# A change to a kernel

A Trainium2 kernel in raw Bass. Each change is traced through the code before it is run; then its result is given, and at the end why.

## The inputs

The reference program's inputs, by name, type and shape:

~~~text
x: float32 [100000, 32]
src: int32 [25000]
dst: int32 [25000]
edge_attr_10: float32 [25000, 10]
edge_attr_3: float32 [25000, 3]
edge_weight: float32 [25000]
L0_gnn_W1: float32 [10, 16]
L0_gnn_W2: float32 [16, 896]
L1_gnn_Wq: float32 [4, 32, 32]
L1_gnn_Wk: float32 [4, 32, 32]
L1_gnn_Wv: float32 [4, 32, 32]
L1_gnn_Wout: float32 [32, 32]
~~~

## The kernel

This version passes the check below. Parts that the changes do not touch are left out, as marked.

~~~python
import numpy as np
import concourse.bass as bass
from concourse import mybir
from contextlib import ExitStack
F32 = mybir.dt.float32
I32 = mybir.dt.int32
BF16 = mybir.dt.bfloat16
F16 = mybir.dt.float16
ALU = mybir.AluOpType
ACT = mybir.ActivationFunctionType
AX = mybir.AxisListType.X
P = 128
FEAT = 32
EMB = 10
HID = 16
MOUT = 8
HEADS = 4
# ... lines 18 to 23 left out
def build_gnn(nc, x, src, dst, attr10, attr3, weight, W1, W2, Wq, Wk, Wv, Wout, out):
    N = x.shape[0]
    E = src.shape[0]
    GA = 7
    T = -(-E // P)
    T = -(-T // (4 * GA)) * (4 * GA)
    TAIL = E - (P - 1) * T
    NG = T // GA
    SC = 4 * MOUT
    VU = 2 * MOUT
    OG = 3 * MOUT
    OUTS = 2 * OG
# ... lines 36 to 38 left out
    UNITS = 5
    KU = SLOTS * VU
    TACT = 3
# ... lines 42 to 46 left out
    ND = NG
    DLAST = RPP - (ND - 1) * DR
    DREM = N - P * RPP
    assert 0 < TAIL <= T and NG % 2 == 0 and GA % 2 == 1 and NCH % 2 == 1 and T % GA == 0 and 0 < DLAST < DR and DREM <= P and HEADS == 4
    assert N <= 4 * 25600 and UNITS * GA == CH * NCH
    HALF = T // 2
# ... lines 53 to 69 stand in the diff
            return ctx.enter_context(nc.sbuf_tensor(name, shape, dt))
        def pb(name, cols=512):
            return ctx.enter_context(nc.psum_tensor(name, [P, cols], F32))
        def sem(name):
            return ctx.enter_context(nc.semaphore(name))
# ... lines 75 to 82 left out
        ridx = sb("sum_row_index", [P, T], I32)
# ... lines 84 to 87 left out
        same = sb("same", [P, T + 1])
# ... lines 89 to 105 left out
        h1d = part(h1d_area, 0, T, FEAT)
        at = 0
# ... lines 108 to 126 left out
        at = 2 * GA * HID * OG
        msgT = part(h1d_area, at, FEAT, GA + 1)
        at += FEAT * (GA + 1)
# ... lines 130 to 135 stand in the diff
        embB = sb("emb_of_group", [P, GA, EMB])
        embT = sb("embT", [GA * EMB, P])
# ... lines 138 to 144 left out
        seg_b = part(area_a, 2 * HEADS * T, HEADS, T)
        seg_m = part(area_a, 3 * HEADS * T, HEADS, T)
        at = HEADS * T
        hprod = part(area_a, at, GA, HEADS, FEAT)
        at += GA * HEADS * FEAT
        c1s = part(area_a, at, 2, GA, FEAT)
        at += 2 * GA * FEAT
        q1s = part(area_a, at, 2, GA, FEAT)
        at += 2 * GA * FEAT
        rowsT = part(area_a, at, 2, 2, P)
        at += 4 * P
        assert at <= 4 * HEADS * T
        at = 0
        zbuf = part(run_flat, at, 2, GA, P)
        at += 2 * GA * P
        zT = part(run_flat, at, 2, GA, P)
# ... lines 161 to 172 left out
        yflagT = sameT
        vb = sb("src_everywhere", [P, CT * P])
        steps = sb("steps", [P, CT * P], F16)
        below = sb("below", [P, 4, T], BF16)
        dhi = sb("dst_steps_high", [P, T], F16)
        dlo = sb("dst_steps_low", [P, T], F16)
# ... lines 179 to 186 stand in the diff
        dstat = sb("dstat", [P, 4, DR])
        ident = sb("ident", [P, P])
        identb = sb("identb", [P, P], BF16)
        eps = sb("eps", [P, 1])
# ... lines 191 to 195 left out
        ust = sb("ust", [P, FEAT])
        stat = sb("stat", [P, 4, NR])
        stat_b = sb("stat_b", [P, 2, 4, GA])
        stat_d = sb("stat_d", [P, 4, T])
        share = sb("share", [P, 2, HEADS, GA])
# ... lines 201 to 210 left out
        at = 0
# ... lines 212 to 242 left out
        at = 0
# ... lines 244 to 263 left out
        assert at <= 2 * GA * HID * OG
        small = pb("small")
        turn = [pb("turnA"), pb("turnB")]
# ... lines 267 to 273 stand in the diff
        s_src = sem("src_loaded")
        s_prev = sem("dst_before_loaded")
# ... lines 276 to 342 left out
        s_carT = sem("carries_scanned")
        s_car = sem("carries_ready")
# ... lines 345 to 351 stand in the diff
        s_cnt = sem("counts_ready")
        s_ridx = sem("sum_rows_found")
# ... lines 354 to 357 left out
        s_h1d = sem("dst_h_ready")
        s_bc = sem("src_centred")
# ... lines 360 to 365 stand in the diff
        s_qfree = sem("query_read")
        s_sm = sem("max_subtracted")
# ... lines 368 to 388 left out
        def cols(ap, g, n=GA):
            return ap[:, g * n:(g + 1) * n] if isinstance(g, int) else ap[:, bass.ds(g * n, n)]
        def past(g, n):
            return not isinstance(g, int) or g > n
        def fits(g):
            return not isinstance(g, int) or g < NG
# ... lines 395 to 406 left out
        def _(sp):
            sp.wait_ge(s_pad, 1)
            edge_loads(sp, dst_i, dst, s_dst)
            edge_loads(sp, idx_s, src, s_src)
            sp.wait_ge(s_padf, 1)
# ... lines 412 to 415 left out
            sp.dma_start(edge_i[1:P, 0:1], border, allow_slow_non_contiguous=True).then_inc(s_borders, 16)
            border = dst[T:(P - 1) * T].rearrange("(p n) -> p n", n=T)[:, 0:1]
            sp.dma_start(edge_i[0:P - 2, 1:2], border, allow_slow_non_contiguous=True).then_inc(s_borders, 16)
# ... lines 419 to 423 left out
            sp.wait_ge(s_w2p, 1)
            for place, which in enumerate((0, 0, 1, 1, 2, 0)):
                rows = slice(place * VU, (place + 1) * VU)
                for u in range(2):
                    sp.dma_start(w_s[rows, u, :, :], w2s_part[u * VU:(u + 1) * VU, which]).then_inc(s_w2, 16)
                sp.dma_start(w_v[rows, :, :], w2v_part[:, which]).then_inc(s_w2, 16)
# ... lines 430 to 436 left out
            def load(d):
                n = rows_of(d)
                sp.dma_start(xin[:, 0:n, :].rearrange("p r f -> p (r f)"), slice_of(xrows, d, n)).then_inc(s_xl, 16)
                if n == DLAST:
                    sp.dma_start(xin[0:DREM, DLAST, :], x[P * RPP:N, :]).then_inc(s_xl, 16)
            def store(d):
                n = rows_of(d)
                sp.wait_ge(s_ddone, d + 1)
                sp.dma_start(slice_of(orows, d, n), xin[:, 0:n, :].rearrange("p r f -> p (r f)")).then_inc(s_dout, 16)
                if n == DLAST:
                    sp.dma_start(out[P * RPP:N, :], xin[0:DREM, DLAST, :]).then_inc(s_dout, 16)
            def reload(d):
                sp.wait_ge(s_dout, d * 16)
                load(d)
            def store_run(g):
                sp.wait_ge(s_runc, g + 1)
                sp.dma_start(cols(rs_rows, g), cols(run, g)).then_inc(s_rs, 16)
            load(0)
            sp.wait_ge(s_zero, 1)
            sp.dma_start(rs[NONE_ROW:NONE_ROW + 1, :], zero_row).then_inc(s_zeroD, 16)
            sp.wait_ge(s_srcS, 1)
# ... lines 458 to 493 stand in the diff
            nc.gpsimd.memset(ident[:], 0.0).then_inc(s_id0, 1)
            nc.gpsimd.iota(row_base[:], [[0, 1]], base=0, channel_multiplier=T).then_inc(s_base, 1)
            pool.wait_ge(s_id0, 1)
            nc.gpsimd.affine_select(out=ident[:], in_=ident[:], compare_op=ALU.not_equal, fill=1.0, base=0,
                                    pattern=[[-1, P]], channel_multiplier=1).then_inc(s_id, 1)
            pool.wait_ge(s_id, 1)
            nc.gpsimd.tensor_copy(identb[:], ident[:]).then_inc(s_id, 1)
# ... lines 501 to 509 left out
            pool.wait_ge(s_rs, 16 * NG)
# ... lines 511 to 514 left out
            nc.gpsimd.indirect_dma_start(
                rs, bass.IndirectOffsetOnAxis(ap=rowidx[:, 0:1], axis=0), fixrow[:], None
            ).then_inc(s_fixd, 16)
# ... lines 518 to 528 stand in the diff
                    pool.wait_ge(s_orow, t // GA + 1)
                nc.gpsimd.indirect_dma_start(
                    out, bass.IndirectOffsetOnAxis(ap=sidx[:, t:t + 1], axis=0), aggr[:, t, :], None,
# ... lines 532 to 540 left out
        def _(act):
# ... lines 542 to 560 left out
            nc.scalar.activation(length, length2, ACT.Sqrt).then_inc(s_vstd, 1)
            act.wait_ge(s_srcT, 1)
            nc.scalar.copy(src_turned, turn[1][0:HALF, 0:2 * P].rearrange("p (a e) -> p a e", a=2)).then_inc(s_srcS, 1)
            act.wait_ge(s_wT, 1)
            nc.scalar.copy(wqkvT, turn[0][0:FEAT, 0:3 * P].rearrange("p (a e) -> p a e", a=3)).then_inc(s_wTs, 1)
            act.wait_ge(s_gps, 1)
            nc.scalar.activation(gu[:, 0, :], sums[0:FEAT, 0:P], ACT.Copy, scale=float(FEAT) ** -0.5)
            nc.scalar.activation(gu[:, 1, :], sums[0:FEAT, P:2 * P], ACT.Copy,
                                 scale=1.0 / HEADS).then_inc(s_gsb, 1)
            act.wait_ge(s_gsb, 1)
            for t in range(4):
                rows = slice(t * FEAT, (t + 1) * FEAT)
                act.dma_start(gbd[rows, t, :], gu[:, 0, :]).then_inc(s_gbd, 16)
                act.dma_start(ust[rows, :], gu[:, 1, rows]).then_inc(s_gbd, 16)
            def square(n):
                act.wait_ge(s_cen, n + 1)
                nc.scalar.activation(sqr, cen, ACT.Square).then_inc(s_sq, 1)
                nc.scalar.activation(cen, cen, ACT.Relu).then_inc(s_pos, 1)
            def deviation(n):
                act.wait_ge(s_var, n + 1)
                nc.scalar.activation(stat[:, 2, :], stat[:, 1, :], ACT.Sqrt, bias=eps[:, 0:1],
                                     scale=1.0 / FEAT).then_inc(s_std, 1)
            def dense_square(d):
                act.wait_ge(s_dcen, d + 1)
                nc.scalar.activation(dsqr[:], dcen[:], ACT.Square).then_inc(s_dsq, 1)
            def dense_deviation(d):
                act.wait_ge(s_dvar, d + 1)
                nc.scalar.activation(dstat[:, 2, :], dstat[:, 1, :], ACT.Sqrt, bias=eps[:, 0:1],
                                     scale=1.0 / FEAT).then_inc(s_dstd, 1)
            def stage_emb(n):
                nc.scalar.copy(embB[:], cols(emb, n)).then_inc(s_embB, 1)
            def take_emb(n):
                act.wait_ge(s_embT, n + 1)
                nc.scalar.copy(embT[:], small[0:GA * EMB, 0:P]).then_inc(s_embS, 1)
            def hidden(n, b):
# ... lines 596 to 598 left out
                nc.scalar.activation(hid[:, b].rearrange("p t j -> p (t j)"), small[:, P:P + GA * HID], ACT.Relu,
                                     scale=2.0 ** 0.5 / (4 * EMB ** 0.5)).then_inc(s_hid, 1)
# ... lines 601 to 606 left out
            def turned(n, b, chunks):
                for c in chunks:
                    act.wait_ge(s_turn, n * NCH + (c + 1))
                    nc.scalar.copy(stackT[b][:, c * CH:(c + 1) * CH, :].rearrange("c u e -> c (u e)"),
                                   turn[(b + c) % 2][0:KU, :].bitcast(BF16)[:, 0:CH * P]).then_inc(s_turned, 1)
            def multiply(g, b):
# ... lines 613 to 615 left out
                bank = tens[(b + TACT) % 2][:, :].rearrange("p (a c) -> p a c", a=2)
# ... lines 617 to 628 left out
            def keep_run(g, b):
                act.wait_ge(s_run, g + 1)
                nc.scalar.copy(cols(run, g), runT[:, b, :, 1:].rearrange("p f t -> p t f")).then_inc(s_runc, 1)
# ... lines 632 to 644 left out
            def group(k, b):
                g = k * 2 + b
                next1, next2 = fits(g + 1), fits(g + 2)
                if next1:
                    first_parts(g + 1)
                if past(g, 0):
                    gates(g - 1)
                if next1:
                    second_parts(g + 1)
                    take_emb(g + 1)
                if next2:
                    stage_emb(g + 2)
                multiply(g, b)
                if next2:
                    square(g + 2)
                if b == 0:
                    dense_square(k)
                if next1:
                    hidden(g + 1, 1 - b)
                    turned(g + 1, 1 - b, range(2))
                if next2:
                    deviation(g + 2)
                if b == 0:
                    dense_deviation(k)
                if next1:
                    turned(g + 1, 1 - b, range(2, 3))
                if past(g, 0):
                    keep_run(g - 1, 1 - b)
                if next1:
                    turned(g + 1, 1 - b, range(3, 4))
                flags(g, b)
                if next1:
                    turned(g + 1, 1 - b, range(4, NCH))
            group(0, 0)
            act.wait_ge(s_free0, 1)
# ... lines 680 to 704 stand in the diff
                nc.scalar.activation(cols(run, half, T // 2), cols(h1d, half, T // 2), ACT.Square).then_inc(s_dq, 1)
            def dst_deviation(half):
                act.wait_ge(s_dv, half + 1)
                nc.scalar.activation(cols(stat_d[:, 2, :], half, T // 2), cols(stat_d[:, 1, :], half, T // 2),
                                     ACT.Sqrt, bias=eps[:, 0:1], scale=1.0 / FEAT).then_inc(s_dd, 1)
# ... lines 710 to 760 stand in the diff
            pe.wait_ge(s_srcf, 1)
            for a in range(2):
                mm = nc.tensor.transpose(turn[1][0:HALF, a * P:(a + 1) * P], srcf[:, a * HALF:(a + 1) * HALF], ident[:])
            mm.then_inc(s_srcT, 1)
            pe.wait_ge(s_cross, 1)
            for a in range(3):
                mm = nc.tensor.transpose(small[0:FEAT, a * P:(a + 1) * P], crossing[:, a, :], ident[:])
            mm.then_inc(s_crossT, 1)
            pe.wait_ge(s_wl, 16 * N_LOADS)
            for a in range(3):
                mm = nc.tensor.transpose(turn[0][0:FEAT, a * P:(a + 1) * P], wqk[:, a, :], ident[:])
            mm.then_inc(s_wT, 1)
            pe.wait_ge(s_wTs, 1)
            for h in range(HEADS):
                w = slice(h * FEAT, (h + 1) * FEAT)
                nc.tensor.matmul(sums[0:FEAT, w], wqkvT[:, 0, w], wqkvT[:, 1, w], start=True, stop=True)
                mm = nc.tensor.matmul(sums[0:FEAT, P + h * FEAT:P + (h + 1) * FEAT], wqkvT[:, 2, w], wout,
                                      start=True, stop=True)
            mm.then_inc(s_gps, 1)
# ... lines 780 to 790 left out
            def hidden_product(n):
# ... lines 792 to 794 left out
                nc.tensor.matmul(small[:, P:P + GA * HID], embT[:], w1bd[:], start=True, stop=True).then_inc(s_hps, 1)
            def turn_units(n, b, chunks):
                pe.wait_ge(s_lo, n + 1)
                for c in chunks:
                    if past(n, 0) or c > 1:
                        pe.wait_ge(s_turned, n * NCH + (c - 1))
                    bank = turn[(b + c) % 2][0:KU, :].bitcast(BF16)
                    for i in range(CH):
                        mm = nc.tensor.transpose(bank[:, i * P:(i + 1) * P],
                                                 stack[:, c * CH + i].rearrange("p s c -> p (s c)"), identb[:])
                    mm.then_inc(s_turn, 1)
            def product(g, b, t):
# ... lines 807 to 813 left out
                bank = tens[(b + t) % 2]
# ... lines 815 to 818 left out
                for k in range(3):
                    mm = nc.tensor.matmul(vec[:, :, k * MOUT:(k + 1) * MOUT], stackT[b][:, UNITS * t + 1 + k, :], w_v[:],
                                          start=True, stop=True)
                mm.then_inc(s_tens, 1)
            def sum_tiles(a, b, first, end, terms):
                for j in range(first, end):
                    mm = nc.tensor.matmul(sums[:, a * OUTS:b * OUTS].rearrange("p (c o) -> p c o", o=OG), ident[:],
# ... lines 826 to 833 left out
            def sum_rest(g, half):
# ... lines 835 to 837 left out
                mm = sum_tiles(TACT, GA, half * HID // 2, (half + 1) * HID // 2, HID)
                if half == 1:
                    mm.then_inc(s_sumB, 1)
            def group(k, b):
                g = k * 2 + b
                more = fits(g + 1)
                product(g, b, 0)
                product(g, b, 1)
                if more:
                    turn_emb(g + 1)
                turn_units(g, b, range(2, 4))
                if past(g, 0):
                    sum_rest(g - 1, 0)
                turn_units(g, b, range(4, NCH))
                if past(g, 0):
                    sum_rest(g - 1, 1)
                product(g, b, 2)
                product(g, b, 3)
                if more:
                    hidden_product(g + 1)
                product(g, b, 4)
                sum_first(g)
                if more:
                    turn_units(g + 1, 1 - b, range(1))
                product(g, b, 5)
                if more:
                    turn_units(g + 1, 1 - b, range(1, 2))
                product(g, b, 6)
            turn_emb(0)
            hidden_product(0)
# ... lines 868 to 893 stand in the diff
            def cross(n, done):
                pe.wait_ge(s_ends, done + 1)
# ... lines 896 to 898 left out
                nc.tensor.transpose(small[0:n, P:2 * P], ends[:, 1, 0:n], ident[:]).then_inc(s_endT, 1)
                pe.wait_ge(s_carT, done + 1)
                nc.tensor.transpose(small[:, 2 * P:2 * P + n], carryT[0:n, 0, :], ident[0:n, 0:n])
                nc.tensor.transpose(small[:, 2 * P + FEAT:2 * P + FEAT + n], carryT[0:n, 1, :],
                                    ident[0:n, 0:n]).then_inc(s_car, 1)
            pe.wait_ge(s_tanh, NG)
# ... lines 905 to 965 stand in the diff
            v = nc.vector
            q = slice(96, P)
# ... lines 968 to 980 left out
            v.tensor_scalar(idx_d[:], dstf[:], float(N - 1), None, ALU.min).then_inc(s_idx, 1)
# ... lines 982 to 1016 left out
            v.tensor_copy(crossing[:, 1, 1:FEAT], crossing[:, 1, 0:1].to_broadcast([P, FEAT - 1])).then_inc(s_cross, 1)
# ... lines 1018 to 1112 left out
            def dense_sums(d):
                pieces = 2 if isinstance(d, int) and d == ND - 1 else 1
                dve.wait_ge(s_xl, (d + pieces) * 16)
                v.tensor_reduce(dstat[:, 0, :], xin[:], AX, ALU.add)
            def dense_centre(d):
                v.scalar_tensor_tensor(dcen[:], xin[:], float(FEAT), spread(dstat[:, 0, :], 2, [P, DR, FEAT]),
                                       ALU.mult, ALU.subtract).then_inc(s_dcen, 1)
            def dense_variance(d):
                dve.wait_ge(s_dsq, d + 1)
                v.tensor_reduce(dstat[:, 1, :], dsqr[:], AX, ALU.add).then_inc(s_dvar, 1)
            def dense_scale(d):
                dve.wait_ge(s_dstd, d + 1)
                v.reciprocal(dstat[:, 3, :], dstat[:, 2, :])
                v.drain()
                v.scalar_tensor_tensor(dcen[:], dcen[:], 0.0, spread(dstat[:, 3, :], 2, [P, DR, FEAT]),
                                       ALU.max, ALU.mult)
            def dense_add(d):
                v.drain()
                v.tensor_tensor(xin[:], xin[:], dcen[:], ALU.add).then_inc(s_ddone, 1)
# ... lines 1132 to 1161 left out
            def outputs(g, b):
                dve.wait_ge(s_sumB, g + 1)
                v.tensor_tensor(vmix[:], spread(outs[:, :, VU:OG], 3, [P, GA, MOUT, 3]),
                                spread(cols(unit, g), 2, [P, GA, MOUT, 3]), ALU.mult)
                v.tensor_copy(msgT[:, :, 0:1], runT[:, 1 - b, :, GA:])
                v.drain()
                v.tensor_tensor(vmix[:], vmix[:], outs[:, :, OG:].rearrange("p t (k w) -> p t w k", k=3), ALU.add
                                ).then_inc(s_vmix, 1)
# ... lines 1170 to 1185 left out
            def group(k, b):
# ... lines 1187 to 1221 left out
                if b == 0:
                    dense_variance(k)
# ... lines 1224 to 1244 stand in the diff
                v.drain()
                v.tensor_tensor(found_f[:, 1], above, found_f[:, 0], ALU.subtract)
                v.scalar_tensor_tensor(found_f[:, 0], parts, float(T), found_f[:, 0], ALU.mult, ALU.subtract)
                v.drain()
                v.tensor_scalar(found_f[:, 1], found_f[:, 1], 0.00124, None, ALU.is_gt)
# ... lines 1250 to 1256 stand in the diff
                if far:
                    v.memset(endT[0:n, 0, 0:1], -FAR)
# ... lines 1259 to 1277 left out
            search_steps(0)
            v.drain()
            v.tensor_copy(ends[:, 0, :], runT[:, (NG - 1) % 2, :, GA])
            cross(FEAT, 0, False)
            v.tensor_tensor(fixrow[:], ends[:, 1, :], carry[:, 0, :], ALU.add).then_inc(s_fix, 1)
            search_steps(1)
# ... lines 1284 to 1289 stand in the diff
            v.drain()
# ... lines 1291 to 1297 stand in the diff
                v.tensor_tensor(cols(x1d, half, H), cols(x1d, half, H), cols(run, half, H), ALU.add)
            v.drain()
            for half in range(2):
                v.tensor_reduce(cols(stat_d[:, 0, :], half, H), cols(x1d, half, H), AX, ALU.add)
# ... lines 1302 to 1305 left out
            for half in range(2):
                dve.wait_ge(s_dq, half + 1)
                v.tensor_reduce(cols(stat_d[:, 1, :], half, H), cols(run, half, H), AX, ALU.add).then_inc(s_dv, 1)
            def dst_h(half):
                dve.wait_ge(s_dd, half + 1)
                v.reciprocal(cols(stat_d[:, 3, :], half, H), cols(stat_d[:, 2, :], half, H))
                v.drain()
                v.scalar_tensor_tensor(cols(h1d, half, H), cols(h1d, half, H), 0.0,
# ... lines 1314 to 1322 stand in the diff
                v.drain()
# ... lines 1324 to 1366 stand in the diff
            for h in range(HEADS):
                v.tensor_tensor_scan(seg_f[:, h, :], same_far[:, 0:T], score[:, h, :], -FAR, ALU.add, ALU.max)
                v.tensor_tensor_scan(seg_b[:, h, ::-1], same_far[:, T:0:-1], score[:, h, ::-1], -FAR, ALU.add,
# ... lines 1370 to 1379 left out
            v.tensor_tensor(seg_b, score, seg_m, ALU.subtract).then_inc(s_sm, 1)
# ... lines 1381 to 1394 left out
            v.tensor_tensor(seg_b, seg_b, seg_f, ALU.add)
            cross(HEADS, 2, False)
            for a, run_at in ((0, first_run), (1, last_run)):
                for h in range(HEADS):
# ... lines 1399 to 1421 stand in the diff
                v.tensor_copy(yrowT[:, :, 1:].rearrange("p f t -> p t f"),
                              turn[b][:, 0:GA * FEAT].rearrange("p (t f) -> p t f", t=GA)).then_inc(s_yread, 1)
                v.drain()
                dve.wait_ge(s_yflag, g + 1)
                v.tensor_tensor_scan(yrunT[:, b].rearrange("p f t -> p (f t)"),
                                     yflagT[:, b].rearrange("p f t -> p (f t)"),
                                     yrowT.rearrange("p f t -> p (f t)"), 0.0, ALU.mult, ALU.add).then_inc(s_yfree, 1)
                v.tensor_tensor(ytmp, yrowT[:, :, 1:], spread(cols(first_run, g), 1, [P, FEAT, GA]), ALU.mult)
                v.drain()
# ... lines 1431 to 1436 stand in the diff
            v.drain()
            v.tensor_tensor(fixrow[:], x1d[:, 0, :], ends[:, 1, :], ALU.add)
            v.drain()
            v.tensor_tensor(fixrow[:], fixrow[:], h1d[:, 0, :], ALU.add)
# ... lines 1441 to 1459 left out
~~~

## The check

Each version is built for the chip and then run in the instruction-level simulator with its race detector on. The run must end, and the outputs must be finite and agree with the reference within bounds. A version can fail by a data race, a semaphore race, a deadlock, NaN or inf, wrong values, a read of memory that it has not written, or a refusal by the build. The simulator fills memory that was never written with NaN and refuses most reads of bytes that still belong to an earlier tile. The race detector takes semaphore waits and drains, with what follows from them, as order. Queue order serves between TensorE's matmuls and transposes, except in the row-tile case below; on another engine it does not order a compute instruction's write after an earlier compute instruction's read, whatever the distance. It also counts as data races, when nothing orders them, two engines on one PSUM bank and 32-partition quadrant, reads included; two matmuls from different row tiles of one tiling mode into one bank and quadrant; and two Pool instructions in which different Q7 cores both read or both write the same 16 partitions, the cores being counted from each operand's start partition. A wait on an engine's compute instruction covers its earlier compute instructions. Most reads of SBUF or PSUM bytes last written under another tensor's name are refused, padding included.

## Change 1, to the kernel above

~~~diff
--- before.py
+++ after.py
@@ -53,17 +53,14 @@
     CT = 14
     NCHUNK = T // CT
     PAIRS = CT // 2
-    BTILES = 2 * CT
-    NB = T // BTILES
-    assert NB * BTILES == T and HALF <= P and 2 * T <= 512
+    assert NCHUNK * CT == T and CT % 2 == 0 and HALF <= P and 2 * T <= 512
     NONE_ROW = P * T
     rs = nc.dram_tensor("run_sums", [P * T + 1, FEAT], F32, kind="Internal").ap()
     src_cols = nc.dram_tensor("src_by_columns", [T, P], F32, kind="Internal").ap()
-    PAIRS1 = NG // 2
-    D1 = PAIRS1
-    GROUPS2 = [g for g in range(3, NG) if g % 3 != 2][:ND - D1]
-    assert len(GROUPS2) == ND - D1
-    slice_of_group = {g: D1 + i for i, g in enumerate(GROUPS2)}
+    NP = NG // 2
+    C1 = 4
+    NPS = NCHUNK - C1
+    assert ND == 2 * NP and 1 < NPS < NP - 1
     ctx = ExitStack()
     with ctx:
         def sb(name, shape, dt=F32):
@@ -130,6 +127,7 @@
         runT = part(h1d_area, at, 2, FEAT, GA + 1)
         at += 2 * FEAT * (GA + 1)
         assert at <= T * FEAT
+        rows_blk = sb("dst_rows_of_group", [P, GA * FEAT])
         sameT = sb("sameT", [P, 2, FEAT, GA + 1])
         vmix = sb("vmix", [P, GA, MOUT, 3])
         gate = sb("gate", [P, 2, GA, VU])
@@ -179,8 +177,8 @@
         one_col = sb("one_column", [P, 1], F16)
         bias_q = sb("bias_of_src", [P, T])
         greater = sb("counts_greater", [P, T])
-        found_i = sb("found_i", [P, BTILES], I32)
-        found_f = sb("found_f", [P, 2, BTILES])
+        found_i = sb("found_i", [P, CT], I32)
+        found_f = sb("found_f", [P, 2, CT])
         xin = sb("xin", [P, DR, FEAT])
         dcen = sb("dcen", [P, DR, FEAT])
         dsqr = sb("dsqr", [P, DR, FEAT])
@@ -267,7 +265,7 @@
         tens = [pb("tens0", 1024), pb("tens1", 1024)]
         sums = pb("sums")
         outs = sums[:, 0:GA * OUTS].rearrange("p (t o) -> p t o", o=OUTS)
-        parts_of = small[:, 384:384 + 2 * BTILES].rearrange("p (b t) -> p b t", b=2)
+        parts_of = small[:, 384:384 + 2 * CT].rearrange("p (b t) -> p b t", b=2)
         s_pad = sem("edge_list_pads_set")
         s_padf = sem("feature_pads_set")
         s_dst = sem("dst_loaded")
@@ -345,7 +343,7 @@
         s_fix = sem("fix_rows_ready")
         s_fixd = sem("fix_rows_scattered")
         s_back = sem("running_sums_reloaded")
-        s_rsg = [sem(f"sums_gathered{g}") for g in range(NG)]
+        s_rsg = [sem("sums_gathered0"), sem("sums_gathered1")]
         s_vb = sem("src_spread")
         s_S = sem("steps_ready")
         s_diff = sem("differences_ready")
@@ -360,6 +358,7 @@
         s_bq = sem("src_squared")
         s_bv = sem("src_variance_summed")
         s_bd = sem("src_deviation_ready")
+        s_hdB = sem("dst_rows_staged")
         s_hdT = sem("dst_rows_turned")
         s_hdS = sem("turned_dst_rows_on_sbuf")
         s_q = sem("query_ready")
@@ -458,36 +457,34 @@
             for a in range(2):
                 sp.dma_start(src_cols[a * HALF:(a + 1) * HALF, :], src_turned[:, a, :]).then_inc(s_srcD, 16)
             sp.wait_ge(s_srcD, 32)
+            src_flat = src_cols.rearrange("(o t) e -> o (t e)", o=1)
             def spread_src(c):
-                sp.dma_start(vb[:, :], src_cols[c * CT:(c + 1) * CT, :].rearrange("(o t) e -> o (t e)", o=1)
-                             .to_broadcast([P, CT * P])).then_inc(s_vb, 16)
+                rows = src_flat[:, c * (CT * P):(c + 1) * (CT * P)] if isinstance(c, int) else \
+                    src_flat[:, bass.ds(c * (CT * P), CT * P)]
+                sp.dma_start(vb[:, :], rows.to_broadcast([P, CT * P])).then_inc(s_vb, 16)
             spread_src(0)
-            with sp.Fori(0, PAIRS1) as k:
+            with sp.Fori(0, NP) as k:
                 store_run(k * 2)
                 store(k)
                 reload(k + 1)
                 store_run(k * 2 + 1)
-            chunk = 1
-            for c in range(1, 5):
+            for c in range(1, C1 + 1):
                 sp.wait_ge(s_S, c)
-                sp.wait_ge(s_diff, PAIRS * c)
                 spread_src(c)
                 if c == 1:
                     sp.wait_ge(s_fixd, 16)
                     sp.dma_start(run[:, :, :], rs_rows).then_inc(s_back, 16)
-                chunk = c + 1
-            for g in range(NG):
-                if g in slice_of_group:
-                    d = slice_of_group[g]
-                    store(d)
-                    if d + 1 < ND:
-                        reload(d + 1)
-                if g % 2 == 1 and chunk < NCHUNK:
-                    sp.wait_ge(s_S, chunk)
-                    sp.wait_ge(s_diff, PAIRS * chunk)
-                    spread_src(chunk)
-                    chunk += 1
-            assert chunk == NCHUNK
+            with sp.Fori(0, NPS - 1) as k:
+                store(k + NP)
+                reload(k + (NP + 1))
+                sp.wait_ge(s_S, k + (C1 + 1))
+                spread_src(k + (C1 + 1))
+            with sp.Fori(NPS - 1, NP - 2) as k:
+                store(k + NP)
+                reload(k + (NP + 1))
+            store(ND - 2)
+            reload(ND - 1)
+            store(ND - 1)
             sp.wait_ge(s_dout, 16 * (ND + 1))
         @block.gpsimd
         def _(pool):
@@ -518,11 +515,13 @@
             pool.wait_ge(s_fixd, 16)
             pool.wait_ge(s_zeroD, 16)
             for t in range(T):
-                if t % BTILES == 0:
-                    pool.wait_ge(s_ridx, t // BTILES + 1)
+                if t % CT == 0:
+                    pool.wait_ge(s_ridx, t // CT + 1)
+                if t % GA == 0 and t // GA > 1:
+                    pool.wait_ge(s_bc, t // GA - 1)
                 nc.gpsimd.indirect_dma_start(
                     aggr[:, t, :], None, rs, bass.IndirectOffsetOnAxis(ap=ridx[:, t:t + 1], axis=0)
-                ).then_inc(s_rsg[t // GA], 16)
+                ).then_inc(s_rsg[t // GA % 2], 16)
             pool.wait_ge(s_dout, 16 * (ND + 1))
             for t in range(T):
                 if t % GA == 0:
@@ -680,25 +679,25 @@
             act.wait_ge(s_srcD, 32)
             act.wait_ge(s_gbd, 16 * 8)
             group(0, 1)
-            with act.Fori(1, PAIRS1 - 1) as k:
+            with act.Fori(1, NP - 1) as k:
                 group(k, 0)
                 group(k, 1)
-            group(PAIRS1 - 1, 0)
-            group(PAIRS1 - 1, 1)
+            group(NP - 1, 0)
+            group(NP - 1, 1)
             gates(NG - 1)
             keep_run(NG - 1, 1)
             def compare(c):
+                of = cols(bias_q, c, CT)
+                to = cols(greater, c, CT)
                 for i in range(PAIRS):
-                    q = c * PAIRS + i
-                    act.wait_ge(s_diff, q + 1)
-                    bank = (sums, turn[1])[q % 2]
+                    act.wait_ge(s_diff, c * PAIRS + (i + 1))
+                    bank = (sums, turn[1])[i % 2]
                     for j in range(2):
-                        t = 2 * q + j
+                        t = 2 * i + j
                         last = nc.scalar.activation(below[:, t % 4], bank[:, j * T:(j + 1) * T], ACT.Sigmoid,
-                                                    bias=bias_q[:, t:t + 1], scale=256.0,
-                                                    accum_out=greater[:, t:t + 1])
+                                                    bias=of[:, t:t + 1], scale=256.0, accum_out=to[:, t:t + 1])
                     last.then_inc(s_cnt, 1)
-            for c in range(4):
+            for c in range(C1):
                 compare(c)
             def dst_square(half):
                 act.wait_ge(s_dc, half + 1)
@@ -710,51 +709,72 @@
             for half in range(2):
                 dst_square(half)
                 dst_deviation(half)
-            def src_square(g):
+            def src_square(g, b):
                 act.wait_ge(s_bc, g + 1)
-                nc.scalar.activation(q1s[:, g % 2], c1s[:, g % 2], ACT.Square).then_inc(s_bq, 1)
-            def src_deviation(g):
+                nc.scalar.activation(q1s[:, b], c1s[:, b], ACT.Square).then_inc(s_bq, 1)
+            def src_deviation(g, b):
                 act.wait_ge(s_bv, g + 1)
-                nc.scalar.activation(stat_b[:, g % 2, 2, :], stat_b[:, g % 2, 1, :], ACT.Sqrt, bias=eps[:, 0:1],
+                nc.scalar.activation(stat_b[:, b, 2, :], stat_b[:, b, 1, :], ACT.Sqrt, bias=eps[:, 0:1],
                                      scale=1.0 / FEAT).then_inc(s_bd, 1)
-            def take_turned(g):
+            def stage_rows(g):
+                nc.scalar.copy(rows_blk.rearrange("p (t f) -> p t f", f=FEAT), cols(h1d, g)).then_inc(s_hdB, 1)
+            def take_turned(g, b):
                 act.wait_ge(s_hdT, g + 1)
-                if g > 1:
+                if past(g, 1):
                     act.wait_ge(s_q, g - 1)
-                nc.scalar.copy(rowsT[:, g % 2, 0, :], turn[0][:, 0:P])
-                nc.scalar.copy(rowsT[0:3 * FEAT, g % 2, 1, :], turn[0][0:3 * FEAT, P:2 * P]).then_inc(s_hdS, 1)
-            chunk = 4
-            take_turned(0)
-            src_square(0)
-            for g in range(NG):
-                if g in slice_of_group:
-                    dense_square(slice_of_group[g])
-                src_deviation(g)
-                if g in slice_of_group:
-                    dense_deviation(slice_of_group[g])
-                if g + 1 < NG:
-                    take_turned(g + 1)
-                    src_square(g + 1)
-                if g % 2 == 1 and chunk < NCHUNK:
-                    compare(chunk)
-                    chunk += 1
-            assert chunk == NCHUNK
+                nc.scalar.copy(rowsT[:, b, 0, :], turn[0][:, 0:P])
+                nc.scalar.copy(rowsT[0:3 * FEAT, b, 1, :], turn[0][0:3 * FEAT, P:2 * P]).then_inc(s_hdS, 1)
+            def group2(k, b, found):
+                g = k * 2 + b
+                if b == 0:
+                    dense_square(k + NP)
+                src_deviation(g, b)
+                if b == 0:
+                    dense_deviation(k + NP)
+                if fits(g + 1):
+                    take_turned(g + 1, 1 - b)
+                    if fits(g + 2):
+                        stage_rows(g + 2)
+                    src_square(g + 1, 1 - b)
+                if found and b == 1:
+                    compare(k + C1)
+            act.wait_ge(s_h1d, 1)
+            stage_rows(0)
+            take_turned(0, 0)
+            act.wait_ge(s_h1d, 2)
+            stage_rows(1)
+            src_square(0, 0)
+            group2(0, 0, True)
+            group2(0, 1, True)
+            with act.Fori(1, NPS) as k:
+                group2(k, 0, True)
+                group2(k, 1, True)
+            with act.Fori(NPS, NP - 1) as k:
+                group2(k, 0, False)
+                group2(k, 1, False)
+            group2(NP - 1, 0, False)
+            group2(NP - 1, 1, False)
             act.wait_ge(s_sm, 1)
             nc.scalar.activation(seg_m, seg_b, ACT.Exp).then_inc(s_e, 1)
-            def take_weighted(g):
+            def take_weighted(g, b):
                 act.wait_ge(s_zT, g + 1)
-                if g > 1:
+                if past(g, 1):
                     act.wait_ge(s_y, g - 1)
-                nc.scalar.copy(zT[:, g % 2, 0:4, :].rearrange("c t e -> c (t e)"), tens[g % 2][:, 0:4 * P])
-                nc.scalar.copy(zT[:, g % 2, 4:GA, :].rearrange("c t e -> c (t e)"), tens[g % 2][:, 4 * P:GA * P]
+                nc.scalar.copy(zT[:, b, 0:4, :].rearrange("c t e -> c (t e)"), tens[b][:, 0:4 * P])
+                nc.scalar.copy(zT[:, b, 4:GA, :].rearrange("c t e -> c (t e)"), tens[b][:, 4 * P:GA * P]
                                ).then_inc(s_zS, 1)
-            def output_flags(g):
+            def output_flags(g, b):
                 act.wait_ge(s_yfree, g + 1)
-                nc.scalar.copy(yflagT[:, g % 2, :, 1:], cols(same, g)[:, None, :].to_broadcast([P, FEAT, GA])
+                nc.scalar.copy(yflagT[:, b, :, 1:], cols(same, g)[:, None, :].to_broadcast([P, FEAT, GA])
                                ).then_inc(s_yflag, 1)
-            for g in range(NG):
-                output_flags(g)
-                take_weighted(g)
+            def group3(k, b):
+                output_flags(k * 2 + b, b)
+                take_weighted(k * 2 + b, b)
+            group3(0, 0)
+            group3(0, 1)
+            with act.Fori(1, NP) as k:
+                group3(k, 0)
+                group3(k, 1)
         @block.tensor
         def _(pe):
             pe.wait_ge(s_id, 2)
@@ -868,26 +888,30 @@
             turn_units(0, 0, range(2))
             group(0, 0)
             group(0, 1)
-            with pe.Fori(1, PAIRS1 - 1) as k:
+            with pe.Fori(1, NP - 1) as k:
                 group(k, 0)
                 group(k, 1)
-            group(PAIRS1 - 1, 0)
-            group(PAIRS1 - 1, 1)
+            group(NP - 1, 0)
+            group(NP - 1, 1)
             sum_rest(NG - 1, 0)
             sum_rest(NG - 1, 1)
             def search(c):
                 pe.wait_ge(s_S, c + 1)
-                if c % 2 == 0 and c > 3:
-                    pe.wait_ge(s_ridx, c // 2 - 1)
+                place = c % 2 if isinstance(c, int) and c < C1 else 0
+                if not isinstance(c, int) or c >= C1:
+                    pe.wait_ge(s_ridx, c)
+                elif c > 1:
+                    pe.wait_ge(s_ridx, c - 1)
                 for i in range(PAIRS):
-                    q = c * PAIRS + i
-                    if q > 1:
-                        pe.wait_ge(s_cnt, q - 1)
-                    bank = (sums, turn[1])[q % 2]
+                    if i == 0 and past(c, 0):
+                        pe.wait_ge(s_cnt, c * PAIRS)
+                    elif i > 1 or past(c, 0):
+                        pe.wait_ge(s_cnt, c * PAIRS + (i - 1))
+                    bank = (sums, turn[1])[i % 2]
                     for j in range(2):
-                        of = steps[:, (2 * i + j) * P:(2 * i + j + 1) * P]
-                        tile = (c % 2) * CT + 2 * i + j
-                        nc.tensor.matmul(parts_of[:, (c // 2) % 2, tile:tile + 1], of, one_col[:], start=True, stop=True)
+                        tile = 2 * i + j
+                        of = steps[:, tile * P:(tile + 1) * P]
+                        nc.tensor.matmul(parts_of[:, place, tile:tile + 1], of, one_col[:], start=True, stop=True)
                         nc.tensor.matmul(bank[:, j * T:(j + 1) * T], of, dhi[:], start=True, stop=False)
                         mm = nc.tensor.matmul(bank[:, j * T:(j + 1) * T], of, dlo[:], start=False, stop=True)
                     mm.then_inc(s_diff, 1)
@@ -905,61 +929,74 @@
             pe.wait_ge(s_vmix, NG)
             search(0)
             cross(FEAT, 0)
-            for c in range(1, 4):
+            for c in range(1, C1):
                 search(c)
             def turn_rows(g):
-                if g == 0:
-                    pe.wait_ge(s_h1d, 1)
-                if g == NG // 2:
-                    pe.wait_ge(s_h1d, 2)
-                if g > 0:
+                pe.wait_ge(s_hdB, g + 1)
+                if past(g, 0):
                     pe.wait_ge(s_hdS, g)
-                rows = cols(h1d, g).rearrange("p t f -> p (t f)")
-                nc.tensor.transpose(turn[0][:, 0:P], rows[:, 0:P], ident[:])
-                nc.tensor.transpose(turn[0][0:3 * FEAT, P:2 * P], rows[:, P:], ident[:]).then_inc(s_hdT, 1)
-            def query(g):
+                nc.tensor.transpose(turn[0][:, 0:P], rows_blk[:, 0:P], ident[:])
+                nc.tensor.transpose(turn[0][0:3 * FEAT, P:2 * P], rows_blk[:, P:], ident[:]).then_inc(s_hdT, 1)
+            def query(g, b):
                 pe.wait_ge(s_hdS, g + 1)
-                if g > 1:
+                if past(g, 1):
                     pe.wait_ge(s_qfree, g - 1)
-                nc.tensor.matmul(tens[g % 2][:, 0:4 * P], rowsT[:, g % 2, 0, :],
+                nc.tensor.matmul(tens[b][:, 0:4 * P], rowsT[:, b, 0, :],
                                  gbd[:, :, :].rearrange("p t e -> p (t e)"), start=True, stop=True)
-                nc.tensor.matmul(tens[g % 2][:, 4 * P:GA * P], rowsT[0:3 * FEAT, g % 2, 1, :],
+                nc.tensor.matmul(tens[b][:, 4 * P:GA * P], rowsT[0:3 * FEAT, b, 1, :],
                                  gbd[0:3 * FEAT, 0:3, :].rearrange("p t e -> p (t e)"),
                                  start=True, stop=True).then_inc(s_q, 1)
+            def group2(k, b, found):
+                g = k * 2 + b
+                if fits(g + 1):
+                    turn_rows(g + 1)
+                query(g, b)
+                if found and b == 1:
+                    search(k + C1)
             pe.wait_ge(s_gbd, 16 * 8)
-            chunk = 4
             turn_rows(0)
-            for g in range(NG):
-                if g + 1 < NG:
-                    turn_rows(g + 1)
-                query(g)
-                if g % 2 == 1 and chunk < NCHUNK:
-                    search(chunk)
-                    chunk += 1
+            group2(0, 0, True)
+            group2(0, 1, True)
+            with pe.Fori(1, NPS) as k:
+                group2(k, 0, True)
+                group2(k, 1, True)
+            with pe.Fori(NPS, NP - 1) as k:
+                group2(k, 0, False)
+                group2(k, 1, False)
+            group2(NP - 1, 0, False)
+            group2(NP - 1, 1, False)
             cross(HEADS, 1)
             cross(HEADS, 2)
-            def turn_weighted(g):
+            def turn_weighted(g, b):
                 pe.wait_ge(s_z, g + 1)
-                if g > 1:
+                if past(g, 1):
                     pe.wait_ge(s_zS, g - 1)
                 else:
                     pe.wait_ge(s_qfree, NG)
                 for t in range(GA):
-                    mm = nc.tensor.transpose(tens[g % 2][:, t * P:(t + 1) * P], zbuf[:, g % 2, t, :], ident[:])
+                    mm = nc.tensor.transpose(tens[b][:, t * P:(t + 1) * P], zbuf[:, b, t, :], ident[:])
                 mm.then_inc(s_zT, 1)
-            def outputs(g):
+            def outputs(g, b):
                 pe.wait_ge(s_zS, g + 1)
-                if g > 1:
+                if past(g, 1):
                     pe.wait_ge(s_yread, g - 1)
                 for t in range(GA):
-                    mm = nc.tensor.matmul(turn[g % 2][:, t * FEAT:(t + 1) * FEAT], zT[:, g % 2, t, :], ust[:],
+                    mm = nc.tensor.matmul(turn[b][:, t * FEAT:(t + 1) * FEAT], zT[:, b, t, :], ust[:],
                                           start=True, stop=True)
                 mm.then_inc(s_y, 1)
-            turn_weighted(0)
-            for g in range(NG):
-                if g + 1 < NG:
-                    turn_weighted(g + 1)
-                outputs(g)
+            def group3(k, b):
+                g = k * 2 + b
+                if fits(g + 1):
+                    turn_weighted(g + 1, 1 - b)
+                outputs(g, b)
+            turn_weighted(0, 0)
+            group3(0, 0)
+            group3(0, 1)
+            with pe.Fori(1, NP - 1) as k:
+                group3(k, 0)
+                group3(k, 1)
+            group3(NP - 1, 0)
+            group3(NP - 1, 1)
             cross(FEAT, 3)
         @block.vector
         def _(dve):
@@ -1224,21 +1261,21 @@
                 multiply(g, b, 6)
             group(0, 0)
             group(0, 1)
-            with dve.Fori(1, PAIRS1 - 1) as k:
+            with dve.Fori(1, NP - 1) as k:
                 group(k, 0)
                 group(k, 1)
-            group(PAIRS1 - 1, 0)
-            group(PAIRS1 - 1, 1)
+            group(NP - 1, 0)
+            group(NP - 1, 1)
             outputs(NG - 1, 1)
             messages(NG - 1, 1)
             def search_steps(c):
-                dve.wait_ge(s_vb, 16 * (c + 1))
-                if c > 0:
-                    dve.wait_ge(s_diff, PAIRS * c)
+                dve.wait_ge(s_vb, (c + 1) * 16)
+                if past(c, 0):
+                    dve.wait_ge(s_diff, c * PAIRS)
                 v.tensor_scalar(steps[:], vb[:], first_dst[:, 0:1], None, ALU.is_ge).then_inc(s_S, 1)
-            def decode(b):
-                dve.wait_ge(s_cnt, 2 * PAIRS * (b + 1))
-                above, parts = cols(greater, b, BTILES), parts_of[:, b % 2]
+            def decode(c):
+                dve.wait_ge(s_cnt, (c + 1) * PAIRS)
+                above, parts = cols(greater, c, CT), parts_of[:, c % 2 if isinstance(c, int) and c < C1 else 0]
                 v.tensor_copy(found_i[:], above)
                 v.drain()
                 v.tensor_copy(found_f[:, 0], found_i[:])
@@ -1250,7 +1287,7 @@
                 v.drain()
                 v.scalar_tensor_tensor(found_f[:, 0], found_f[:, 0], float(-1 - NONE_ROW), found_f[:, 1], ALU.add, ALU.mult)
                 v.drain()
-                v.tensor_scalar(cols(ridx, b, BTILES), found_f[:, 0], float(NONE_ROW), None, ALU.add).then_inc(s_ridx, 1)
+                v.tensor_scalar(cols(ridx, c, CT), found_f[:, 0], float(NONE_ROW), None, ALU.add).then_inc(s_ridx, 1)
             def cross(n, done, far):
                 v.drain().then_inc(s_ends, 1)
                 dve.wait_ge(s_endT, done + 1)
@@ -1284,6 +1321,7 @@
             v.tensor_scalar(same_far[:], same[:], FAR, -FAR, ALU.mult, ALU.add)
             decode(0)
             search_steps(2)
+            decode(1)
             search_steps(3)
             dve.wait_ge(s_back, 16)
             v.tensor_tensor(run[:, :, :], run[:, :, :], spread(is_last[:], 2, [P, T, FEAT]), ALU.mult)
@@ -1291,7 +1329,8 @@
             for f in range(FEAT):
                 v.tensor_tensor_scan(run[:, ::-1, f], holds[:, ::-1], run[:, ::-1, f], carry[:, 1, f:f + 1],
                                      ALU.mult, ALU.add)
-            decode(1)
+            decode(2)
+            decode(3)
             x1d = xs[:, :, 1, :]
             H = T // 2
             for half in range(2):
@@ -1314,9 +1353,9 @@
                                        spread(cols(stat_d[:, 3, :], half, H), 2, [P, H, FEAT]), ALU.max, ALU.mult
                                        ).then_inc(s_h1d, 1)
             dst_h(0)
-            def source_rows(g):
-                dve.wait_ge(s_rsg[g], 16 * GA)
-                b = g % 2
+            def source_rows(k, b):
+                dve.wait_ge(s_rsg[b], (k + 1) * (16 * GA))
+                g = k * 2 + b
                 v.tensor_tensor(cols(aggr, g), cols(aggr, g), cols(xs, g)[:, :, 0, :], ALU.add)
                 v.drain()
                 v.tensor_reduce(stat_b[:, b, 0, :], cols(aggr, g), AX, ALU.add)
@@ -1324,43 +1363,48 @@
                 v.scalar_tensor_tensor(c1s[:, b], cols(aggr, g), float(FEAT),
                                        spread(stat_b[:, b, 0, :], 2, [P, GA, FEAT]), ALU.mult,
                                        ALU.subtract).then_inc(s_bc, 1)
-            chunk = 4
-            source_rows(0)
-            dst_h(1)
-            for g in range(NG):
-                b = g % 2
-                d = slice_of_group.get(g)
-                if d is not None:
-                    dense_sums(d)
+            def group2(k, b, found):
+                g = k * 2 + b
+                if b == 0:
+                    dense_sums(k + NP)
                     v.drain()
-                    dense_centre(d)
+                    dense_centre(k + NP)
                 dve.wait_ge(s_bq, g + 1)
                 v.tensor_reduce(stat_b[:, b, 1, :], q1s[:, b], AX, ALU.add).then_inc(s_bv, 1)
-                if d is not None:
-                    dense_variance(d)
-                if g + 1 < NG:
-                    source_rows(g + 1)
+                if b == 0:
+                    dense_variance(k + NP)
+                if fits(g + 1):
+                    source_rows(k + b, 1 - b)
                 dve.wait_ge(s_bd, g + 1)
                 v.reciprocal(stat_b[:, b, 3, :], stat_b[:, b, 2, :])
                 v.drain()
                 v.scalar_tensor_tensor(cols(aggr, g), c1s[:, b], 0.0, spread(stat_b[:, b, 3, :], 2, [P, GA, FEAT]),
                                        ALU.max, ALU.mult)
-                if d is not None:
-                    dense_scale(d)
+                if b == 0:
+                    dense_scale(k + NP)
                 v.drain()
                 dve.wait_ge(s_q, g + 1)
                 v.tensor_tensor(hprod, tens[b][:, 0:GA * P].rearrange("p (t h f) -> p t h f", t=GA, h=HEADS),
                                 spread(cols(aggr, g), 2, [P, GA, HEADS, FEAT]), ALU.mult).then_inc(s_qfree, 1)
-                if d is not None:
-                    dense_add(d)
+                if b == 0:
+                    dense_add(k + NP)
                 v.drain()
                 v.tensor_reduce(cols(score.rearrange("p h t -> p t h"), g), hprod, AX, ALU.add)
-                if g % 2 == 1 and chunk < NCHUNK:
-                    search_steps(chunk)
-                    if chunk % 2 == 1:
-                        decode(chunk // 2)
-                    chunk += 1
-            assert chunk == NCHUNK
+                if found and b == 1:
+                    search_steps(k + C1)
+                    decode(k + C1)
+            source_rows(0, 0)
+            dst_h(1)
+            group2(0, 0, True)
+            group2(0, 1, True)
+            with dve.Fori(1, NPS) as k:
+                group2(k, 0, True)
+                group2(k, 1, True)
+            with dve.Fori(NPS, NP - 1) as k:
+                group2(k, 0, False)
+                group2(k, 1, False)
+            group2(NP - 1, 0, False)
+            group2(NP - 1, 1, False)
             v.drain()
             v.tensor_scalar(first_far, first_run[:], FAR, -FAR, ALU.mult, ALU.add)
             v.tensor_scalar(last_far, last_run[:], FAR, -FAR, ALU.mult, ALU.add)
@@ -1399,23 +1443,22 @@
                     v.scalar_tensor_tensor(seg_b[:, h, :], run_at[:], carry[:, a, h:h + 1], seg_b[:, h, :], ALU.mult,
                                            ALU.add)
                 v.drain()
-            def weighted(g):
-                b = g % 2
-                v.reciprocal(share[:, b], seg_b[:, :, g * GA:(g + 1) * GA])
-                v.drain()
-                v.tensor_tensor(share[:, b], share[:, b], seg_m[:, :, g * GA:(g + 1) * GA], ALU.mult)
-                v.drain()
-                if g > 1:
+            def weighted(g, b):
+                at = slice(g * GA, (g + 1) * GA) if isinstance(g, int) else bass.ds(g * GA, GA)
+                v.reciprocal(share[:, b], seg_b[:, :, at])
+                v.drain()
+                v.tensor_tensor(share[:, b], share[:, b], seg_m[:, :, at], ALU.mult)
+                v.drain()
+                if past(g, 1):
                     dve.wait_ge(s_zT, g - 1)
                 v.tensor_tensor(zbuf[:, b].rearrange("p t (h f) -> p t h f", h=HEADS),
                                 spread(cols(aggr, g), 2, [P, GA, HEADS, FEAT]),
                                 share[:, b].rearrange("p h t -> p t h")[:, :, :, None]
                                 .to_broadcast([P, GA, HEADS, FEAT]), ALU.mult).then_inc(s_z, 1)
-            weighted(0)
-            for g in range(NG):
-                b = g % 2
-                if g + 1 < NG:
-                    weighted(g + 1)
+            def group3(k, b):
+                g = k * 2 + b
+                if fits(g + 1):
+                    weighted(g + 1, 1 - b)
                 v.tensor_tensor(ysum[:, b], cols(x1d, g), cols(h1d, g), ALU.add)
                 v.tensor_copy(yrowT[:, :, 0:1], yrunT[:, 1 - b, :, GA:])
                 dve.wait_ge(s_y, g + 1)
@@ -1431,6 +1474,14 @@
                 v.tensor_tensor(yfirst, yfirst, ytmp, ALU.add)
                 v.tensor_tensor(cols(aggr, g), yrunT[:, b, :, 1:].rearrange("p f t -> p t f"), ysum[:, b],
                                 ALU.add).then_inc(s_orow, 1)
+            weighted(0, 0)
+            group3(0, 0)
+            group3(0, 1)
+            with dve.Fori(1, NP - 1) as k:
+                group3(k, 0)
+                group3(k, 1)
+            group3(NP - 1, 0)
+            group3(NP - 1, 1)
             v.drain()
             v.tensor_copy(ends[:, 0, :], yrunT[:, (NG - 1) % 2, :, GA])
             v.tensor_reduce(ends[:, 1, :], yfirst, AX, ALU.add)
~~~

### Trace

1. The hunks, in order.
- Constants: `NP = NG // 2`, `C1 = 4`, `NPS = NCHUNK - C1`. `BTILES` (28) is replaced by `CT` (14).
- SBUF: `rows_blk` is new, and `found_i` and `found_f` are halved.
- PSUM: `parts_of` in `small` is now two places of 14 columns.
- Semaphores: `s_rsg` shrinks from NG to two, and `s_hdB` is new.
- SP: loops replace the unrolled code, and the `s_diff` waits before `spread_src` go.
- Pool: `s_ridx` is per chunk, with a new `s_bc` wait.
- ACT: `compare` uses bank `i % 2`; `stage_rows`, `group2` and `group3` are added.
- PE: `search` has new waits and `place`; `turn_rows` reads `rows_blk`; loops are added.
- DVE: `decode` is per chunk, `decode(1)` moves up, `source_rows` becomes `source_rows(k, b)`, `weighted` becomes `weighted(g, b)`, and `group2` and `group3` are added.

2. Constants. T is a multiple of 28, so NG = T/7, NP = T/14 and NCHUNK = NP. ND = NG = 2·NP holds, and NPS = NP − 4 is below NP − 1. PAIRS is 7, which is odd.

3. SP without the `s_diff` wait: can `spread_src(c)` overwrite `vb` too early? The printed reader of `vb` is `v.tensor_scalar(steps[:], vb[:], ...).then_inc(s_S, 1)`. `sp.wait_ge(s_S, c)` covers the read for chunk c−1. `steps` itself is guarded by `dve.wait_ge(s_diff, c * PAIRS)`. For chunk 4, loop trip k=0 waits for `s_S` 5 and spreads chunk 5. The last trip, k = NPS−2, spreads NCHUNK−1. The count is complete.

4. Dense slices. The first loop stores 0..NP−1. The next two loops store NP..ND−3, then ND−2 and ND−1 follow, with reloads up to ND−1. DVE takes `dense_sums(k + NP)` at b=0. For k = NP−1 it is an integer, so `pieces` is 2 on the final slice. Every slice is met once.

5. Two gather semaphores: can group g+2's completions fill group g's count? Pool does `pool.wait_ge(s_bc, t // GA - 1)` for groups above 1. Group 2 waits for `s_bc` 1, which comes after `source_rows(0, 0)` has passed its wait for 112. Group 4 waits for `s_bc` 3, after group 2's wait for 224. Two groups never share a semaphore in flight, so the hazard the Trainium skill describes under DMA semaphore counts (two DMAs in flight sharing one) is closed. The gathers inside one group are awaited as a whole.

6. Could these waits form a cycle? `source_rows` for group g+1 in `group2` needs chunk (g+1)//2. At g=2k+1 that is chunk k+1, while `decode` has reached at least k+3. Pool's `s_bc` wait is for a group two behind. There is no cycle.

7. `rows_blk`. `stage_rows(0)` follows `s_h1d` 1, and PE waits for `s_hdB` g+1. `stage_rows(g + 2)` follows `take_turned(g + 1)`, whose wait `s_hdT` ≥ g+2 covers the transposes of group g+1. `stage_rows(1)` follows `take_turned(0, 0)`. The bytes are written under their own name before each read. The buffer is 7·32·4 = 896 bytes per partition, less 168 saved in `found_*`; the full sum cannot be formed.

8. Comparison banks. With PAIRS=7, pair 6 of chunk c uses `sums`, and so does pair 0 of chunk c+1. PE waits there for `s_cnt` ≥ c·7, so every earlier compare is finished. Pair 1 goes to `turn[1]` under the same wait. Pair 2 waits for c·7+1, which covers pair 0. `below[:, t % 4]` reuses slots 0 and 1 across the chunk boundary, but ACT waits for `s_diff`, which PE raises after that `s_cnt` wait. Both are ordered.

9. `parts_of`. `small = pb("small")` has 512 fp32 columns, a single bank. Place 0 is columns 384..397 and place 1 is 398..411. The writers are `nc.tensor.matmul(parts_of[:, place, tile:tile + 1], of, one_col[:], ...)` over all partitions. The reader is DVE's `v.scalar_tensor_tensor(found_f[:, 0], parts, float(T), ...)`. Distinct columns protect the bytes. Do they protect the bank? The Trainium skill's PSUM page says two engines on one bank and quadrant collide even at disjoint columns, so an order is required.

10. Chunk 0 by hand. DVE issues `search_steps(0)`, the cross, `search_steps(1)`, the `same_far` operation, then `decode(0)`. The line numbers 1283 to 1286 leave no hidden line there. `decode(0)` now waits for `s_cnt` ≥ 7. PE's `search(1)` waits for `s_S` ≥ 2, raised by `search_steps(1)` before `decode(0)`. For c=1 there is no `s_ridx` wait, since `elif c > 1` is false. At i=0 it waits for `s_cnt` ≥ 7. Its first matmul then writes `small` column 398, and the other tiles follow up to 411.

11. Is `decode(0)`'s read ordered before or after those writes? It would be before if PE waited for `s_ridx` 1 or for an `s_S` raised after the read, but neither wait exists in `search(1)`. It would be after if DVE waited for `s_cnt` 14 or `s_diff` 14 before the read. DVE's wait is 7, and `search_steps(1)` waited only for `s_diff` 7. The drains inside `decode` concern DVE alone. Nothing orders them, and both are released by the same `s_cnt` 7.

12. The former code ordered this. `decode(0)` waited for `2 * PAIRS * (b + 1)` = 14, so all of `search(1)` was done. `search(2)` needed `s_S` 3, which DVE raised after `decode(0)`. The bank was never shared in time.

13. Later pairs. `search(2)` needs `s_S` 3 and `s_ridx` 1, both raised before `decode(1)`, so it is unordered with that read. `search(3)` needs `s_S` 4 and `s_ridx` 2, both before `decode(2)`, with the same result. `search(4)` waits for `s_ridx` 4, so from there on the bank is ordered: chunk 5 waits for `s_ridx` 5, the last chunk for NCHUNK−1.

14. Third phase. `group3` keeps `tens[b]`, `zT[:, b]` and `zbuf[:, b]` in the former two-deep rotation. `past(g, 1)` gives no wait for g=0 and 1, and a wait for g−1 from g=2. The loop runs 1..NP−2 on PE and DVE, then NP−1 unrolled. Nothing new is unordered there.

15. Weighing. Waits complete, values would be right by byte, and no operand is illegal. The fault is the bank `small`, written by TensorE in `search(1)` while VectorE reads it in `decode(0)`, with no ordering on any schedule. It comes early in the search phase, before any other doubtful place. The forecast is a data race reported as a PSUM bank conflict.

Verdict before the run: it fails with a data race (chance of passing: 5 in 100).

### Result

The version failed with a data race.

~~~text
PsumBankConflict: PSUM bank conflict (core 0): DVE READ(small) and the earlier PE WRITE(small) both use PSUM bank 0, partitions 0-31, and nothing orders them: the earlier instruction is PE instruction #2760 and engine DVE is only synchronized with PE instructions through #2750.
Prior Instruction I-4543 :  PE Matmult out=[dt.float32@small_set+401:[[512, 128], [1, 1]]] in=[dt.float16@one_column_set:[[1, 128], [1, 1]], dt.float16@steps_set+384:[[1792, 128], [1, 128]]] start_tensor_calc=True stop_tensor_calc=True tile_size=(128, 128) tile_position=(0, 0) 
Current Instruction I-5666 : DVE TensorScalarPtr out=[dt.float32@found_f_set:[[28, 128], [1, 14]]] in=[dt.float32@small_set+384:[[512, 128], [1, 14]], 196, dt.float32@found_f_set:[[28, 128], [1, 14]]] op0=AluOpType.mult reverse0=False op1=AluOpType.subtract reverse1=False apply_transpose=False is_tensor_scalar_addr=False is_scalar_tensor_tensor=True is_tensor_tensor_scan=False negate_second_output=False 
~~~

## Trying a fix

Steps 10 and 11 found it; step 13 names the same slip for chunks 2 and 3. PE #2760 writes small+401, place 1, tile 3 of `search(1)`, from steps+384; DVE's `decode(0)` reads small+384, synchronized only through #2750. `search` needs `s_ridx` c for every chunk after 0.

~~~diff
--- before.py
+++ after.py
@@ -899,8 +899,6 @@
                 pe.wait_ge(s_S, c + 1)
                 place = c % 2 if isinstance(c, int) and c < C1 else 0
-                if not isinstance(c, int) or c >= C1:
+                if past(c, 0):
                     pe.wait_ge(s_ridx, c)
-                elif c > 1:
-                    pe.wait_ge(s_ridx, c - 1)
                 for i in range(PAIRS):
                     if i == 0 and past(c, 0):
~~~

Each `search(c)` after 0 now starts only when `decode(c - 1)` has read `small`, and each decode waits for its own chunk's 7 counts, so the bank is ordered both ways. The new waits could close a cycle, but DVE issues `search_steps(c)` and `decode(c - 1)` without needing any part of `search(c)` first. The remaining risk is a later fault in the looped phases that this early stop hid; their counts appear complete. Chance of passing: 82 in 100.

The patched version passed the check.

The run confirms the cause and the forecast; the patched version was not run on a chip. The patch cures the fault: writes and reads of `small` are now ordered for chunks 1 to 3. It gives up their overlap. `search(3)` now waits for `decode(2)`, which stands after the `run` scans; moving that decode earlier would free it. The second place in `parts_of` now separates nothing in time and could go.

## Why change 1 failed

The deciding rule, one bank and quadrant for two engines even at disjoint columns, is in the check, the message and the Trainium skill's PSUM page. By that page a chip would be harmed where the accesses coincide: collision error and wrong data (not run).

Before the change, `decode(0)`'s wait for 14 put its read after `search(1)`, and `search(2)` needed an `s_S` raised after that read.

The trace in hindsight. The forecast was right. Steps 9 to 11 decided it, and step 13 found the same overlap for chunks 2 and 3, which the repair also removes.

Three slips, none touching the finding. Step 8, "PE waits there for `s_cnt` ≥ c·7": "there" is pair 0 of chunk c+1, whose wait is (c+1)·7; c·7 is right only with c as the chunk being searched, and the conclusion stands. Step 6, "`decode` has reached at least k+3": with T = 196 it stops at chunk 13, so at k = 11 that is k+2 and at k = 12 k+1; the needed chunk k+1 is still there. Step 14, "gives no wait for g=0 and 1": `turn_weighted` has `else: pe.wait_ge(s_qfree, NG)`.

The patched version keeps the `s_rsg` and `rows_blk` parts that steps 5 to 7 closed, and it passed the check with them.

To carry over. When a consumer's wait is shortened from two chunks to one and both chunks use one PSUM bank and quadrant, check that the consumer's read is still ordered, before or after, with the producer's writes of the next chunk. Separate columns of one PSUM bank and quadrant do not replace that order between two engines.
